# A change to a kernel

A Trainium2 kernel in raw Bass. Each change is traced through the code before it is run; then its result is given, and at the end why.

## The inputs

From the reference program:

~~~python
kernel_name = 'mk_xattn_ffn_d1_seqx_r4_2b2fab'
~~~

The reference program's inputs, by name, type and shape:

~~~text
x: float32 [16, 128, 256]
ctx_1024: float32 [16, 128, 256]
mask_Bx1x1xS2_ik0: int32 [16, 1, 1, 128]
mask_1x1xSxS2_ik0: int32 [1, 1, 128, 128]
L0_xattn_Wq: float32 [256, 256]
L0_xattn_bq: float32 [256]
L0_xattn_Wk: float32 [256, 256]
L0_xattn_bk: float32 [256]
L0_xattn_Wv: float32 [256, 256]
L0_xattn_bv: float32 [256]
L0_ffn_Ws1: float32 [256, 1024]
L0_ffn_bs1: float32 [1024]
L0_ffn_Ws2: float32 [512, 256]
L0_ffn_bs2: float32 [256]
L0_ffn_We1: float32 [12, 256, 1536]
L0_ffn_be1: float32 [12, 1536]
L0_ffn_We2: float32 [12, 768, 256]
L0_ffn_be2: float32 [12, 256]
L0_ffn_Wr: float32 [256, 12]
L0_ffn_br: float32 [12]
~~~

## The kernel

This version passes the check below. Parts that the changes do not touch are left out, as marked.

~~~python
import concourse.bass as bass
from concourse import mybir
P = 128
B, S, D = 16, 128, 256
H, HD = 16, 16
N = B * S
PAIRS = B // 2
E = 12
HR, HS = 3 * D, 2 * D
KC = D // P
TAU = 1.5
EPS = 1e-5
FILL = -1e30
TILES = N // P
SLOTS = (2 * N + (P - 1) * E + (E - 2)) // P
RING = 3
# ... lines 17 to 22 left out
C_ID, C_UP = 0, P
C_LOQ = 2 * P
C_LOB = C_LOQ + 1
C_ROW = C_LOB + 1
# ... lines 27 to 41 stand in the diff
        n = 1
        for k in shape[1:]:
            n *= k
        return n * (2 if dt == bf16 else 4)
    offset_of = {}
    def put(name, shape, dt, where=at):
        t = nc.alloc_sbuf_tensor_at(name, shape, dt, offset=where[0])
        offset_of[name] = where[0]
        where[0] += (size(shape, dt) + 31) // 32 * 32
        return t
    x_all = put("x_all", [P, TILES * D], f32)
    xn2_all = put("xn2_all", [P, TILES * D], f32)
    const = put("const", [P, C_ALL], f32)
    bias_tab = put("bias_tab", [P, D], f32r)
    ident_b = put("ident_b", [P, P], bf16)
    upper_b = put("upper_b", [P, P], bf16)
    ones_b = put("ones_b", [P, P], bf16)
# ... lines 59 to 63 left out
    logits = put("logits", [P, TILES, E], f32)
    xrow = put("xrow", [P, 2, D], f32)
# ... lines 66 to 74 left out
    mv2 = put("mv2", [P, 2, 2], f32)
    ve2 = put("ve2", [P, 2], f32)
# ... lines 77 to 87 stand in the diff
    ring = put("ring", [P, RING, SLOT_W], f32r)
    ring_at = at[0] - RING * SLOT_W * 4
# ... lines 90 to 95 left out
    y_row = put("y_row", [P, 2, D], f32)
# ... lines 97 to 99 left out
    mask_b = put("mask_b", [P, B, S], bf16, own)
    xn2p = put("xn2p", [P, 2, D], f32, own)
# ... lines 102 to 146 left out
    rt = [offset_of["pad_b"]]
    lg = put("lg", [P, TILES, E], f32, rt)
    eq = put("eq", [P, TILES, E], f32, rt)
    pick1 = put("pick1", [P, TILES, E], f32, rt)
    pick2 = put("pick2", [P, TILES, E], f32, rt)
# ... lines 152 to 168 stand in the diff
    up_bias = put("up_bias", [P, RING, 2 * HR], f32, ub)
    assert ub[0] <= nc.sbuf_top and offset_of["up_bias_s"] >= offset_of["up_bias"] + 2 * 2 * HR * 4
    ga = [ring_at + SLOT_W * 4]
    gath = put("gath", [P, TILES, 2, D], f32, ga)
    ident = const[:, C_ID:C_ID + P]
    ps_s = nc.alloc_psum_tensor("ps_s", [P, 4, 512], f32)
    ps_t = nc.alloc_psum_tensor("ps_t", [P, 2, 512], f32)
    ps_o = nc.alloc_psum_tensor("ps_o", [P, 512], f32)
    ps_x = nc.alloc_psum_tensor("ps_x", [P, 512], f32)
    step_bank = [ps_x[:, :], ps_t[:, 1, :]]
    hid_bank = [ps_t[:, 0, 0:D], ps_t[:, 1, 0:D], ps_s[:, 3, 0:D]]
    def sem(name):
        return nc.alloc_semaphore(name)
    const_in, x_in, x_rest_in, ctx_in, wq_in, wk_in, wv_in = map(sem, (
        "const_in", "x_in", "x_rest_in", "ctx_in", "wq_in", "wk_in", "wv_in"))
    bias_in, mask_in, misc_in, zero_out, shared_in = map(sem, (
        "bias_in", "mask_in", "misc_in", "zero_out", "shared_in"))
    consts_ready, masks_ready, w_hi, w_ready, bias_cut_done, bias_ready = map(sem, (
        "consts_ready", "masks_ready", "w_hi", "w_ready", "bias_cut_done", "bias_ready"))
    scores_ready, shifted, maxed, exp_done, pt_ready, pt_copied, pv_done, normed = map(sem, (
# ... lines 189 to 195 stand in the diff
        "xb_ready", "xb_hi", "xb_free", "ln1_var", "ln1_rs", "ln2_var", "ln2_rs", "xn1_ready",
        "xn2_ready", "xn2_saved"))
    vstep, mstep, nstep, ln1_bn, pstep, pstep2, pconv = map(sem, (
        "vstep", "mstep", "nstep", "ln1_bn", "pstep", "pstep2", "pconv"))
# ... lines 200 to 205 stand in the diff
    up_ready = [sem(f"up_ready{i}") for i in range(3)]
    up_copied = [sem(f"up_copied{i}") for i in range(3)]
    first_bias_in, up_bias_in = sem("first_bias_in"), sem("up_bias_in")
    gelu_done = [sem(f"gelu_done{i}") for i in range(3)]
    hid_done = [sem(f"hid_done{i}") for i in range(3)]
    ht_ready = [sem(f"ht_ready{i}") for i in range(3)]
    ht_hi = [sem(f"ht_hi{i}") for i in range(3)]
    ht_lo = [sem(f"ht_lo{i}") for i in range(3)]
    y_ready, y_done, shared_bias_in, sel_down_ready = map(sem, (
        "y_ready", "y_done", "shared_bias_in", "sel_down_ready"))
    y_half = sem("y_half")
    raw1_in, raw2_in, conv_hi, converted = map(sem, ("raw1_in", "raw2_in", "conv_hi", "converted"))
    gathered = [sem(f"gathered{t}") for t in range(TILES)]
    combined, stored = sem("combined"), sem("stored")
# ... lines 220 to 233 stand in the diff
            body(i * 2 + 1, 1, False, False)
# ... lines 235 to 239 left out
    def pieces(routed):
# ... lines 241 to 253 stand in the diff
        def _(sp):
            sp.dma_start(x_all[:, 0:2 * D].rearrange("p (t d) -> p t d", d=D),
                         x_d[0:2 * P, :].rearrange("(t p) d -> p t d", p=P)).then_inc(x_in, 16)
            sp.dma_start(cbuf[:, :, :], ctx_d[0:2 * P, :].rearrange("(t p) d -> p t d", p=P)).then_inc(ctx_in, 16)
            sp.dma_start(wk_raw[:, :, :], wk_d.rearrange("(c p) n -> p c n", p=P)).then_inc(wk_in, 16)
            sp.dma_start(wv_raw[:, :, :], wv_d.rearrange("(c p) n -> p c n", p=P)).then_inc(wv_in, 16)
            sp.dma_start(wq_raw[:, :, :], wq_d.rearrange("(c p) n -> p c n", p=P)).then_inc(wq_in, 16)
# ... lines 261 to 269 left out
            sp.wait_ge(xb_ready, PROJ.index("cT") + 1)
            load_ctx(1)
            sp.wait_ge(w_ready, 3)
            sp.dma_start(stage1[:, 0:W1S].rearrange("p (c n) -> p c n", c=KC),
                         ws1_d.rearrange("(c p) n -> p c n", p=P)).then_inc(shared_in, 16)
            sp.dma_start(stage2[:, 0:W2S].rearrange("p (c n) -> p c n", n=D),
# ... lines 276 to 297 stand in the diff
            with sp.Fori(0, (PAIRS - 4) // 2) as i:
# ... lines 299 to 334 stand in the diff
            sp.wait_ge(stored, 16 * TILES)
        @block.tensor
        def _(pe):
# ... lines 338 to 343 left out
            def step(s, pp, par, idx, bank):
                if not (isinstance(idx, int) and idx < 2):
                    pe.wait_ge(xb_free, idx - 1)
                ps = step_bank[bank]
# ... lines 348 to 363 left out
                else:
                    for b in range(2):
# ... lines 366 to 371 left out
                        last = pe_.matmul(ps[:, b * D:(b + 1) * D], sel_v[:, :], bias_tab[:, :],
# ... lines 373 to 379 stand in the diff
                    last = transposes(ps, xn2p, 2)
                else:
                    for b in range(2):
                        for c in range(KC):
# ... lines 384 to 389 stand in the diff
                if not (isinstance(p, int) and p == 0 and n < 2):
# ... lines 391 to 443 left out
            def pair(p, par, first, last):
                for n in range(4):
# ... lines 446 to 459 stand in the diff
                    if prev:
# ... lines 461 to 488 left out
            def hid_transposes(t, s, i):
# ... lines 490 to 492 left out
                    pe.wait_ge(ht_lo[i], n_before)
# ... lines 494 to 505 stand in the diff
                for i in range(pieces(routed)):
# ... lines 507 to 509 left out
                if not (isinstance(t, int) and t == 0):
                    pe.wait_ge(y_done, t)
                for i in range(pieces(routed)):
                    for c in range(2):
                        a = 2 * w1 + (2 * i + c) * 2 * D
                        first = i == 0 and c == 0
# ... lines 516 to 520 left out
                        pe_.matmul(ps_o[:, 0:D], hTl[i][:, c, :], weights(place, a, D), start=False, stop=False)
# ... lines 522 to 551 stand in the diff
                return pe.value_load(tab_ring[0:1, bass.ds(s, 1)], min_val=0, max_val=RING - 1)
            def expert_ready(s):
# ... lines 554 to 564 stand in the diff
            pe.wait_ge(shifted, UNITS)
            up(0, 0, 0, False, SH)
            out_transposes(B - 1)
# ... lines 568 to 590 stand in the diff
                prev = ring_place(i * TURN)
                for k in range(TURN):
# ... lines 593 to 606 stand in the diff
        @block.scalar
        def _(sc):
            sc.dma_start(const[:, :], const_d).then_inc(const_in, 16)
# ... lines 610 to 618 left out
            def step(s, pp, par, idx, bank):
                ps = step_bank[bank]
# ... lines 621 to 652 left out
            def router(s, idx, bank):
                if s == "r":
                    ps = step_bank[bank]
# ... lines 656 to 669 left out
                step(s, 0, 0, k, k % 2)
# ... lines 671 to 685 stand in the diff
                    next_step()
# ... lines 687 to 725 left out
            def tile(t, s, routed, prev_routed=None, last=False):
                if prev_routed is not None:
                    hid_hi(t - 1, s - 1, 0)
                    hid_hi(t - 1, s - 1, 1)
                gelu(t, s, 0)
                if prev_routed:
                    hid_hi(t - 1, s - 1, 2)
                    pick_down(s - 1)
                if routed:
                    gelu(t, s, 1)
                if not last:
                    x_hi(t + 1, routed)
                gelu(t, s, 2 if routed else 1)
                if prev_routed:
                    y_low(t - 1, s - 1)
# ... lines 741 to 762 left out
        def _(ve):
            own_steps = [0]
            def chain(ins):
                own_steps[0] += 1
                ins.then_inc(vstep, 1)
                ve.wait_ge(vstep, own_steps[0])
# ... lines 769 to 893 left out
                    last.then_inc(ln2_var, 1)
# ... lines 895 to 913 stand in the diff
                    softmax_shift(p * 4 + n, n, next_step if n == 0 and todo else None)
# ... lines 915 to 920 left out
                        ln2_apply(p - 1)
# ... lines 922 to 977 stand in the diff
                                        const[:, C_SLOT:C_SLOT + SLOTS].rearrange("p (s o) -> p s o", o=1).broadcast_to(wide),
                                        over_tiles(cum_e[:, 0:E - 1]), ALU.is_ge))
# ... lines 980 to 985 stand in the diff
                                  ALU.is_equal).then_inc(tables_ready, 1)
# ... lines 987 to 1026 left out
            def tile(t, s, routed, prev_routed=None, last=False, place=None, prev_s=None, par=None, turn=None):
                if routed:
                    place = ve.value_load(tab_ring[0:1, bass.ds(s, 1)], min_val=0, max_val=RING - 1)
                if prev_routed is not None:
                    hid_lo(t - 1, s - 1, 0)
                add_bias(t, s, 0, routed, place)
                if prev_routed is not None:
                    hid_lo(t - 1, s - 1, 1)
                gate(t, s, 0)
                add_bias(t, s, 1, routed, place)
                if prev_routed:
                    hid_lo(t - 1, s - 1, 2)
                if routed:
                    gate(t, s, 1)
                    add_bias(t, s, 2, routed, place)
                if not last:
                    x_lo(t + 1)
                gate(t, s, 2 if routed else 1)
                if prev_routed is not None:
                    y_copy(t - 1, s - 1 if prev_s is None else prev_s, prev_routed, par, turn)
# ... lines 1047 to 1054 left out
            router("l", PAIRS - 1, PAIR_STEPS_END + 1, 1)
# ... lines 1056 to 1071 stand in the diff
            tile(FRONT, 0, True, False, prev_s=FRONT - 1)
            choice_weights()
# ... lines 1074 to 1100 left out
        def _(gp):
# ... lines 1102 to 1131 left out
            SH, PIECE = RING - 1, 512
# ... lines 1133 to 1140 left out
            gp.wait_ge(converted, 1)
            load_raw1(0)
            load_raw2(0)
            def pair(p, par, first, last):
                if not first:
# ... lines 1146 to 1151 stand in the diff
                gp.dma_start(up_bias[:, e % RING, :],
                             bias_d[e, 0:2 * HR].partition_broadcast(P))\
                    .then_inc(up_bias_in if e else first_bias_in, 16)
            def expert(e):
# ... lines 1156 to 1171 left out
                gp.wait_ge(converted, e + 2)
# ... lines 1173 to 1177 left out
            gp.wait_ge(pv_done, 2 * UNITS)
# ... lines 1179 to 1193 stand in the diff
                if e == 2:
                    gp.wait_ge(y_done, FRONT)
                else:
                    done = gp.value_load(tab_cum[0:1, e - RING:e - RING + 1], min_val=1, max_val=SLOTS + FRONT)
                    gp.wait_ge(y_done, done)
# ... lines 1199 to 1207 left out
            gp.wait_ge(raw2_in, 16 * (E + 1))
            gp.wait_ge(up_bias_in, 16 * E)
            convert_down(stage2[:, 0:W2S], ring[:, BACK_PLACE, 2 * W1S:2 * W1S + 2 * W2S], 2 * E + 4).then_inc(converted, 1)
            gp.wait_ge(y_done, FRONT + SLOTS)
            for par in range(2):
                gp.wait_ge(y_out[par], 16 * ((SLOTS + 1 - par) // 2))
            for t in range(TILES):
# ... lines 1215 to 1221 stand in the diff
    import concourse.bacc as bacc
# ... lines 1223 to 1249 left out
    c[:, C_LOB] = np.arange(P) >= ROWS
# ... lines 1251 to 1256 stand in the diff
        "pad": arr("mask_Bx1x1xS2_ik0").reshape(B * S).astype(np.int32),
# ... lines 1258 to 1269 left out
~~~

## The check

Each version is built for the chip and then run in the instruction-level simulator with its race detector on. The run must end, and the outputs must be finite and agree with the reference within bounds. A version can fail by a data race, a semaphore race, a deadlock, NaN or inf, wrong values, a read of memory that it has not written, or a refusal by the build. The simulator fills memory that was never written with NaN and refuses most reads of bytes that still belong to an earlier tile.

## Change 1, to the kernel above

~~~diff
--- before.py
+++ after.py
@@ -27,15 +27,17 @@
 C_RANK = C_ROW + 1
 C_SLOT = C_RANK + E
 C_STEP = C_SLOT + SLOTS
-C_ALL = C_STEP + E - 1
+C_REGION = C_STEP + E - 1
+C_ALL = C_REGION + E
+REGION = N
+REGIONS = E + 1
 def build(nc, x_d, ctx_d, pad_d, sub_d, wq_d, wk_d, wv_d, bq_d, bk_d, bias_d, tab_d, ws1_d, ws2_d, w1_d,
           w2_d, wr_d, br_d, const_d, out_d):
     f32, f32r = mybir.dt.float32, mybir.dt.float32r
     bf16, i32 = mybir.dt.bfloat16, mybir.dt.int32
     ALU, ACT, AX = mybir.AluOpType, mybir.ActivationFunctionType, mybir.AxisListType
     vec, act, pool, pe_ = nc.vector, nc.scalar, nc.gpsimd, nc.tensor
-    xn2_dram = nc.dram_tensor("xn2_dram", (N, D), f32, kind="Internal").ap()
-    rows_in = nc.dram_tensor("rows_in", (SLOTS * P, D), f32, kind="Internal").ap()
+    rows_in = nc.dram_tensor("rows_in", (REGIONS * REGION, D), f32, kind="Internal").ap()
     rows_out = nc.dram_tensor("rows_out", (SLOTS * P, D), f32, kind="Internal").ap()
     at = [((nc.sbuf_base + 63) // 64) * 64]
     def size(shape, dt):
@@ -77,11 +79,13 @@
     rs2 = put("rs2", [P, 2], f32)
     w_top = put("w_top", [P, 2, TILES], f32)
     idx_top = put("idx_top", [P, 2, TILES], i32)
+    idx_out = put("idx_out", [P, 2, TILES], i32)
     top = put("top", [P, 2, TILES], f32)
     ex = put("ex", [P, TILES], f32)
     tab_ring = put("tab_ring", [P, SLOTS], i32)
     tab_need = put("tab_need", [P, SLOTS], i32)
     tab_cum = put("tab_cum", [P, E], i32)
+    tab_row = put("tab_row", [P, SLOTS], i32)
     sel_ind = put("sel_ind", [P, SLOTS], f32)
     stage1 = put("stage1", [P, W1R], f32)
     stage2 = put("stage2", [P, W2R], f32)
@@ -152,17 +156,20 @@
     chosen = put("chosen", [P, TILES, E], bf16, rt)
     pos = put("pos", [P, TILES, E], f32, rt)
     best = put("best", [P, TILES], f32, rt)
+    before_b = put("before_b", [P, 2, E], bf16, rt)
+    before_f = put("before_f", [P, E], f32, rt)
+    assert rt[0] <= offset_of["mask_b"]
     cnt_i = put("cnt_i", [P, E], i32, rt)
     cnt_s = put("cnt_s", [P, E], i32, rt)
     tiles_e = put("tiles_e", [P, E], f32, rt)
     cum_e = put("cum_e", [P, E], f32, rt)
     base_e = put("base_e", [P, E], f32, rt)
-    rank_sb = put("rank_sb", [P, (TILES + 1) * E], f32, rt)
     ones_e = put("ones_e", [P, E], f32, rt)
     past = put("past", [P, SLOTS, E - 1], f32, rt)
     past2 = put("past2", [P, SLOTS, E - 1], f32, rt)
     slot_e = put("slot_e", [P, SLOTS], f32, rt)
     slot_r = put("slot_r", [P, SLOTS], f32, rt)
+    slot_f = put("slot_f", [P, SLOTS], f32, rt)
     assert rt[0] <= nc.sbuf_top
     assert rt[0] <= offset_of["up_bias_s"]
     ub = [offset_of["pad_b"]]
@@ -189,7 +196,6 @@
         "scores_ready", "shifted", "maxed", "exp_done", "pt_ready", "pt_copied", "pv_done", "normed"))
     ot_copied, ot_ready = sem("ot_copied"), sem("ot_ready")
     added, idents_ready, setup_ready = sem("added"), sem("idents_ready"), sem("setup_ready")
-    ranks_copied = sem("ranks_copied")
     router_in = sem("router_in")
     v_ones = sem("v_ones")
     xb_ready, xb_hi, xb_free, ln1_var, ln1_rs, ln2_var, ln2_rs, xn1_ready, xn2_ready, xn2_saved = map(sem, (
@@ -200,6 +206,7 @@
     zero_ready = sem("zero_ready")
     chosen_ready, ranks_ready, tables_ready, rows_ready, scattered, ex_ready, gap_ready = map(sem, (
         "chosen_ready", "ranks_ready", "tables_ready", "rows_ready", "scattered", "ex_ready", "gap_ready"))
+    out_rows_ready = sem("out_rows_ready")
     xt_ready, xt_hi, xt_lo = map(sem, ("xt_ready", "xt_hi", "xt_lo"))
     xrow_in = [sem("xrow_in0"), sem("xrow_in1")]
     y_out = [sem("y_out0"), sem("y_out1")]
@@ -220,14 +227,23 @@
     PLAN = [["cT", "xT", "k0"], ["v", "k1"], ["r", "q0"], ["q1", "l"]]
     PROJ = [s for unit in PLAN for s in unit if s not in "rl"]
     HI = [s for s in PROJ if s != "v"]
-    def steps(n, first, last):
-        return [s for s in PLAN[n] if (s not in "rl" or not first) and (s in "rl" or not last)]
+    BATCHES = ((0, 8), (8, 12), (12, 16))
+    BATCH_OF = {PAIRS - 3: 0, PAIRS - 1: 1}
+    def batch_in(p):
+        return BATCH_OF.get(p) if isinstance(p, int) else None
+    def steps(p, n, first, last):
+        plan = [s for s in PLAN[n] if (s not in "rl" or not first) and (s in "rl" or not last)]
+        return ["n"] + plan if n == 2 and batch_in(p) is not None else plan
     def before(p, n, k, first, last):
         base = len(PROJ) if first else 9 * p + 5
-        return base + sum(len(steps(m, first, last)) for m in range(n)) + k
+        if isinstance(p, int):
+            base += sum(1 for q in BATCH_OF if q < p)
+        return base + sum(len(steps(p, m, first, last)) for m in range(n)) + k
+    def bank_of(p, par, n, k, first, last):
+        return before(p if isinstance(p, int) else par, n, k, first, last) % 2
     def index_of(s, p, first, last):
         n = [s in unit for unit in PLAN].index(True)
-        return before(p, n, steps(n, first, last).index(s), first, last)
+        return before(p, n, steps(p, n, first, last).index(s), first, last)
     def each_pair(eng, body):
         body(0, 0, True, False)
         with eng.Fori(0, (PAIRS - 4) // 2) as i:
@@ -241,13 +257,13 @@
         return (HR if routed else HS) // D
     def nth(t, s, i):
         return t if i < 2 else s
-    BACK = 5
+    BACK = 8
     FRONT = TILES - BACK
     B0 = FRONT + SLOTS
     BACK_PLACE = E % RING
     ROUTED_IN = 2
-    RANKS_AT = 256
-    PAIR_STEPS_END = 9 * (PAIRS - 1) + 5 + 2
+    FILLS, FILL_ROWS = 8, REGIONS * REGION // (8 * P)
+    PAIR_STEPS_END = 9 * (PAIRS - 1) + 5 + 2 + len(BATCH_OF)
     block = nc.Block()
     with block:
         @block.sync
@@ -276,22 +292,21 @@
                          ws2_d.rearrange("(c p) n -> p c n", p=P)).then_inc(shared_in, 16)
             sp.dma_start(up_bias_s[:, :],
                          bias_d[SHARED_ROW, 0:2 * HS].partition_broadcast(P)).then_inc(shared_bias_in, 16)
+            def fill(c):
+                sp.dma_start(rows_in[bass.ds(c * FILL_ROWS * P, FILL_ROWS * P), :]
+                             .rearrange("(p r) d -> p (r d)", p=P).rearrange("p (r n) -> p r n", n=2 * D),
+                             y_row[:, :, :].rearrange("p (o t) d -> p o (t d)", o=1).broadcast_to([P, FILL_ROWS // 2, 2 * D]))\
+                    .then_inc(zero_out, 16)
             sp.wait_ge(zero_ready, 1)
-            sp.dma_start(rows_in.rearrange("(s p) d -> p s d", p=P),
-                         y_row[:, 0:1, :].broadcast_to([P, SLOTS, D])).then_inc(zero_out, 16)
+            fill(0)
             def save_xn2(q):
                 sp.wait_ge(xn2_ready, q + 1)
                 sp.dma_start(xn2_all[:, bass.ds(q * 2 * D, 2 * D)], xn2p[:, :, :].rearrange("p t d -> p (t d)")).then_inc(xn2_saved, 16)
-                sp.dma_start(xn2_dram[bass.ds(q * 2 * P, 2 * P), :].rearrange("(t p) d -> p t d", p=P),
-                             xn2p[:, :, :]).then_inc(xn2_saved, 16)
-            def load_row(src, t, s, par):
-                if not (isinstance(t, int) and t < 2):
-                    sp.wait_ge(xt_ready, t - 1)
-                sp.dma_start(xrow[:, par, :], src[bass.ds(s * P, P), :]).then_inc(xrow_in[par], 16)
             def pair(p, par, first, last):
                 if not last:
                     sp.wait_ge(xb_ready, index_of("cT", p, first, last) + 1)
                     load_ctx(p + 2)
+                    fill(p + 1)
                 if not first:
                     save_xn2(p - 1)
             pair(0, 0, True, False)
@@ -299,36 +314,33 @@
                 pair(i * 2 + 1, 1, False, False)
                 pair(i * 2 + 2, 0, False, False)
             pair(PAIRS - 3, 1, False, False)
-            save_xn2(PAIRS - 3)
-            save_xn2(PAIRS - 2)
-            sp.wait_ge(xn2_saved, 32)
-            load_row(xn2_dram, 0, 0, 0)
-            load_row(xn2_dram, 1, 1, 1)
-            save_xn2(PAIRS - 1)
-            sp.wait_ge(xn2_saved, 32 * PAIRS)
-            assert FRONT % 2 == 1
-            load_row(xn2_dram, 2, 2, 0)
-            with sp.Fori(1, FRONT // 2) as i:
-                for k in range(2):
-                    load_row(xn2_dram, i * 2 + (k + 1), i * 2 + (k + 1), 1 - k)
+            fill(FILLS - 1)
+            for q in range(PAIRS - 3, PAIRS):
+                save_xn2(q)
+            def row_of(s):
+                return sp.value_load(tab_row[0:1, bass.ds(s, 1)], min_val=0, max_val=(REGIONS * REGION // P - 1) * P)
+            def load_slot(s, par):
+                row = row_of(s)
+                if not (isinstance(s, int) and s < 2):
+                    sp.wait_ge(xt_ready, s + (FRONT - 1))
+                sp.dma_start(xrow[:, par, :], rows_in[bass.ds(row, P), :]).then_inc(xrow_in[par], 16)
+            def store_y(s, par):
+                sp.wait_ge(y_done, s + (FRONT + 1))
+                sp.dma_start(rows_out[bass.ds(s * P, P), :], y_row[:, par, :]).then_inc(y_out[par], 16)
+            sp.wait_ge(xn2_saved, 16 * PAIRS)
+            sp.wait_ge(tables_ready, 1)
             sp.wait_ge(scattered, 16 * 2 * TILES)
-            def store_y(s, par):
-                sp.wait_ge(y_done, FRONT + s + 1)
-                sp.dma_start(rows_out[bass.ds(s * P, P), :], y_row[:, par, :]).then_inc(y_out[par], 16)
-            def load_slot(s, par):
-                load_row(rows_in, s + FRONT, s, (par + FRONT) % 2)
             for s in range(3):
                 load_slot(s, s % 2)
             assert (SLOTS - 3) % 2 == 0
             with sp.Fori(0, (SLOTS - 3) // 2) as i:
                 for k in range(2):
-                    s = i * 2 + (3 + k)
-                    load_slot(s, (3 + k) % 2)
+                    load_slot(i * 2 + (3 + k), (3 + k) % 2)
                     store_y(i * 2 + k, k)
-            for i in range(BACK):
-                load_row(xn2_dram, B0 + i, FRONT + i, (B0 + i) % 2)
-                if i < 3:
-                    store_y(SLOTS - 3 + i, (SLOTS - 3 + i) % 2)
+            sp.wait_ge(xt_ready, B0 - 1)
+            sp.dma_start(xrow[:, SLOTS % 2, :], xn2_all[:, FRONT * D:(FRONT + 1) * D]).then_inc(xrow_in[SLOTS % 2], 16)
+            for i in range(3):
+                store_y(SLOTS - 3 + i, (SLOTS - 3 + i) % 2)
             for t in range(TILES):
                 sp.wait_ge(combined, 2 * (t + 1))
                 sp.dma_start(out_d[t * P:(t + 1) * P, :], x_all[:, t * D:(t + 1) * D]).then_inc(stored, 16)
@@ -373,7 +385,7 @@
                                           start=False, stop=True)
                 last.then_inc(xb_ready, 1)
             def router(s, q, idx, bank):
-                pe.wait_ge(xb_free, idx - (0 if isinstance(idx, int) and idx == PAIR_STEPS_END + 1 else 1))
+                pe.wait_ge(xb_free, idx - (0 if isinstance(idx, int) and idx in (PAIR_STEPS_END - 1, PAIR_STEPS_END + 1) else 1))
                 ps = step_bank[bank]
                 if s == "r":
                     pe.wait_ge(xn2_ready, q + 1)
@@ -384,6 +396,22 @@
                             last = pe_.matmul(ps[:, b * E:(b + 1) * E], xn2T[:, c, b * P:(b + 1) * P], wr[:, c, :],
                                               start=c == 0, stop=c == KC - 1)
                 last.then_inc(xb_ready, 1)
+            def ranks(ps, batch):
+                t0, t1 = BATCHES[batch]
+                out = ps[:, 0:(t1 - t0) * E]
+                pe_.matmul(out, upper_b[:, :], chosen[:, t0:t1, :].rearrange("p t e -> p (t e)"), start=True, stop=False)
+                if batch:
+                    pe_.matmul(out.rearrange("p (t e) -> p t e", e=E), ones_b[:, :],
+                               before_b[:, batch - 1:batch, :].broadcast_to([P, t1 - t0, E]), start=False, stop=False)
+                for j in range(t0, t1 - 1):
+                    k = t1 - 1 - j
+                    last = pe_.matmul(out[:, (j + 1 - t0) * E:].rearrange("p (t e) -> p t e", e=E), ones_b[:, :],
+                                      chosen[:, j:j + 1, :].broadcast_to([P, k, E]), start=False, stop=j == t1 - 2)
+                return last
+            def rank_step(idx, bank, batch):
+                pe.wait_ge(xb_free, idx - 1)
+                pe.wait_ge(chosen_ready, batch + 1)
+                ranks(step_bank[bank], batch).then_inc(xb_ready, 1)
             def scores(p, par, n):
                 b, u = n // 2, n % 2
                 U = p * 4 + n
@@ -446,14 +474,16 @@
                     if n == 0:
                         pe.wait_ge(xb_free, before(p, 0, 0, first, last))
                     scores(p, par, n)
-                    rest = list(enumerate(steps(n, first, last)))
+                    rest = list(enumerate(steps(p, n, first, last)))
                     prev = not (first and n == 0)
                     pn, ppar, pbatch = (n - 1) % 4, par if n else 1 - par, p * 2 + (n - 1) // 2
                     def next_step():
                         if rest:
                             k, st = rest.pop(0)
-                            idx, bank = before(p, n, k, first, last), before(par, n, k, first, last) % 2
-                            if st in ("r", "l"):
+                            idx, bank = before(p, n, k, first, last), bank_of(p, par, n, k, first, last)
+                            if st == "n":
+                                rank_step(idx, bank, batch_in(p))
+                            elif st in ("r", "l"):
                                 router(st, p - 1, idx, bank)
                             else:
                                 step(st, p + 1, 1 - par, idx, bank)
@@ -494,12 +524,18 @@
                 for c in range(2):
                     last = pe_.transpose(hid_bank[i][:, c * P:(c + 1) * P], ag[i][:, 0, c * P:(c + 1) * P], ident)
                 last.then_inc(ht_ready[i], 1)
-            def x_transposes(t, par, turn):
+            def x_slot(t, par, turn):
                 pe.wait_ge(xrow_in[par], (turn + 1) * 16)
-                if not (isinstance(t, int) and t == 0):
+                pe.wait_ge(xt_lo, t)
+                for c in range(KC):
+                    last = pe_.transpose(ps_x[:, c * P:(c + 1) * P], xrow[:, par, c * P:(c + 1) * P], ident)
+                last.then_inc(xt_ready, 1)
+            def x_shared(t, at):
+                pe.wait_ge(xn2_saved, 16 * (at // 2 + 1))
+                if t:
                     pe.wait_ge(xt_lo, t)
                 for c in range(KC):
-                    last = pe_.transpose(ps_x[:, c * P:(c + 1) * P], xrow[:, par, c * P:(c + 1) * P], ident)
+                    last = pe_.transpose(ps_x[:, c * P:(c + 1) * P], xn2_all[:, at * D + c * P:at * D + (c + 1) * P], ident)
                 last.then_inc(xt_ready, 1)
             def down(t, s, routed, place):
                 w1 = W1R if routed else W1S
@@ -522,30 +558,26 @@
                 sel = sel_down if routed else sel_s
                 pe_.matmul(ps_o[:, 0:D], sel[:, :], bias_tab[:, :], start=False, stop=True)\
                     .then_inc(y_ready, 1)
-            def ranks():
-                out = ps_x[:, RANKS_AT:RANKS_AT + (TILES + 1) * E]
-                pe.wait_ge(chosen_ready, 1)
-                pe.wait_ge(xt_lo, ROUTED_IN + 2)
-                pe_.matmul(out[:, 0:TILES * E], upper_b[:, :], chosen[:, :, :].rearrange("p t e -> p (t e)"),
-                           start=True, stop=False)
-                for j in range(TILES - 1):
-                    k = TILES - 1 - j
-                    pe_.matmul(out[:, (j + 1) * E:TILES * E].rearrange("p (t e) -> p t e", e=E), ones_b[:, :],
-                               chosen[:, j:j + 1, :].broadcast_to([P, k, E]), start=False, stop=j == TILES - 2)
-                for j in range(TILES):
-                    last = pe_.matmul(out[:, TILES * E:(TILES + 1) * E], ones_b[:, :], chosen[:, j, :],
-                                      start=j == 0, stop=j == TILES - 1)
+            def last_ranks():
+                pe.wait_ge(chosen_ready, len(BATCHES))
+                bank = ps_s[:, 3, :]
+                t0, t1 = BATCHES[-1]
+                ranks(bank, len(BATCHES) - 1)
+                out = bank[:, (t1 - t0) * E:(t1 - t0 + 1) * E]
+                pe_.matmul(out, ones_b[:, :], before_b[:, len(BATCHES) - 2, :], start=True, stop=False)
+                for j in range(t0, t1):
+                    last = pe_.matmul(out, ones_b[:, :], chosen[:, j, :], start=False, stop=j == t1 - 1)
                 last.then_inc(ranks_ready, 1)
-            def tile(t, s, routed, place, prev, prev_routed=None, last=False, par=None, turn=None):
+            def tile(t, s, routed, place, prev, prev_routed=None, shared_next=None, slot_next=None):
                 for i in range(3):
                     if prev is not None and i < pieces(prev_routed):
                         hid_transposes(t - 1, s - 1, i)
                     if i < pieces(routed):
                         up(t, s, i, routed, place)
-                if not last:
-                    if par is None:
-                        par, turn = (t + 1) % 2, (t + 1) // 2
-                    x_transposes(t + 1, par, turn)
+                if shared_next is not None:
+                    x_shared(t + 1, shared_next)
+                if slot_next is not None:
+                    x_slot(t + 1, *slot_next)
                 if prev is not None:
                     down(t - 1, s - 1, prev_routed, prev)
             def ring_place(s):
@@ -554,11 +586,11 @@
                 need = pe.value_load(tab_need[0:1, bass.ds(s, 1)], min_val=2, max_val=E + 1)
                 pe.wait_ge(converted, need)
             SH = RING - 1
-            TURN_S, TURN = 4, 6
+            TURN = 6
             assert PAIR_STEPS_END % 2 == 0
             prob_transposes(UNITS - 1, 3, 0)
             pe.wait_ge(xb_free, PAIR_STEPS_END - 1)
-            x_transposes(0, 0, 0)
+            x_shared(0, 0)
             prob_transposes(UNITS - 1, 3, 1)
             values(UNITS - 1, 3, 1, B - 1)
             pe.wait_ge(converted, 1)
@@ -568,23 +600,18 @@
             up(0, 0, 1, False, SH)
             router("r", PAIRS - 1, PAIR_STEPS_END, 0)
             router("l", PAIRS - 1, PAIR_STEPS_END + 1, 1)
-            x_transposes(1, 1, 0)
+            x_shared(1, 1)
             pe.wait_ge(xb_free, PAIR_STEPS_END + 2)
-            for s in range(1, ROUTED_IN + 1):
-                tile(s, s, False, SH, SH, False)
-            ranks()
-            pe.wait_ge(ranks_copied, 1)
-            assert (FRONT - 1 - ROUTED_IN) % TURN_S == 0
-            with pe.Fori(0, (FRONT - 1 - ROUTED_IN) // TURN_S) as i:
-                for k in range(TURN_S):
-                    s = i * TURN_S + (k + 1 + ROUTED_IN)
-                    t1 = k + 2 + ROUTED_IN
-                    tile(s, s, False, SH, SH, False, par=t1 % 2, turn=i * (TURN_S // 2) + t1 // 2)
+            for s in range(1, FRONT):
+                tile(s, s, False, SH, SH, False, shared_next=s + 1 if s + 1 < FRONT else None,
+                     slot_next=(0, 0) if s + 1 == FRONT else None)
+                if s == ROUTED_IN:
+                    last_ranks()
             pe.wait_ge(tables_ready, 1)
             pe.wait_ge(first_bias_in, 16)
             place = ring_place(0)
             expert_ready(0)
-            tile(FRONT, 0, True, place, SH, False)
+            tile(FRONT, 0, True, place, SH, False, slot_next=(1, 0))
             turns = (SLOTS - 1) // TURN
             assert turns * TURN == SLOTS - 1
             with pe.Fori(0, turns) as i:
@@ -593,14 +620,13 @@
                     s = i * TURN + (k + 1)
                     place = ring_place(s)
                     expert_ready(s)
-                    t1 = k + 2 + FRONT
-                    tile(s + FRONT, s, True, place, prev, True, par=t1 % 2, turn=i * (TURN // 2) + t1 // 2)
+                    tile(s + FRONT, s, True, place, prev, True, slot_next=(k % 2, i * (TURN // 2) + (k + 2) // 2))
                     prev = place
             prev = ring_place(SLOTS - 1)
             pe.wait_ge(converted, E + 2)
-            tile(B0, SLOTS, False, BACK_PLACE, prev, True)
-            for i in range(1, BACK):
-                tile(B0 + i, 0, False, BACK_PLACE, BACK_PLACE, False, i == BACK - 1)
+            for i in range(BACK):
+                tile(B0 + i, SLOTS if i == 0 else 0, False, BACK_PLACE, BACK_PLACE if i else prev, i == 0,
+                     shared_next=FRONT + i + 1 if i + 1 < BACK else None)
             hid_transposes(B0 + BACK - 1, 0, 0)
             hid_transposes(B0 + BACK - 1, 0, 1)
             down(B0 + BACK - 1, 0, False, BACK_PLACE)
@@ -671,15 +697,15 @@
             def pair(p, par, first, last):
                 for n in range(4):
                     U = p * 4 + n - 1
-                    rest = list(enumerate(steps(n, first, last)))
+                    rest = list(enumerate(steps(p, n, first, last)))
                     prev = not (first and n == 0)
                     def next_step():
                         if rest:
                             k, st = rest.pop(0)
-                            idx, bank = before(p, n, k, first, last), before(par, n, k, first, last) % 2
+                            idx, bank = before(p, n, k, first, last), bank_of(p, par, n, k, first, last)
                             if st in "rl":
                                 router(st, idx, bank)
-                            else:
+                            elif st != "n":
                                 step(st, p + 1, 1 - par, idx, bank)
                     if prev:
                         prob_copy(U, 0)
@@ -895,19 +921,69 @@
             def ln2_apply(q):
                 ve.wait_ge(ln2_rs, q + 1)
                 if not (isinstance(q, int) and q == 0):
-                    ve.wait_ge(xn2_saved, q * 32)
+                    ve.wait_ge(xn2_saved, q * 16)
                 for b in range(2):
                     last = vec.tensor_scalar(xn2p[:, b, :], x_all[:, bass.ds((q * 2 + b) * D, D)], mv2[:, b, 0:1],
                                              rs2[:, b:b + 1], ALU.subtract, ALU.mult)
                 last.then_inc(xn2_ready, 1)
+            rank = const[:, C_RANK:C_RANK + E].rearrange("p (o e) -> p o e", o=1)
+            region = const[:, C_REGION:C_REGION + E].rearrange("p (o e) -> p o e", o=1)
+            def choose(k, batch):
+                t0, t1 = BATCHES[batch]
+                shape = [P, t1 - t0, E]
+                l, q, b = lg[:, t0:t1, :], eq[:, t0:t1, :], best[:, t0:t1]
+                pick = (pick1, pick2)[k][:, t0:t1, :]
+                order = rank.broadcast_to(shape)
+                def over_experts(a):
+                    return a.rearrange("p (t o) -> p t o", o=1).broadcast_to(shape)
+                if k == 0:
+                    chain(vec.tensor_scalar(l, logits[:, t0:t1, :], 1.0 / TAU, None, ALU.mult))
+                chain(vec.tensor_reduce(top[:, k, t0:t1], l, AX.X, ALU.max))
+                chain(vec.tensor_tensor(q, l, over_experts(top[:, k, t0:t1]), ALU.is_equal))
+                chain(vec.tensor_tensor(q, q, order, ALU.mult))
+                chain(vec.tensor_reduce(b, q, AX.X, ALU.max))
+                chain(vec.tensor_tensor(pick, order, over_experts(b), ALU.is_equal))
+                if k == 0:
+                    chain(vec.scalar_tensor_tensor(l, pick, FILL, l, ALU.mult, ALU.add))
+                else:
+                    last = vec.tensor_tensor(ex[:, t0:t1], top[:, 1, t0:t1], top[:, 0, t0:t1], ALU.subtract)
+                    if batch == len(BATCHES) - 1:
+                        last.then_inc(gap_ready, 1)
+                    if batch:
+                        chain(vec.tensor_reduce(before_f[:, :], chosen[:, 0:t0, :].rearrange("p t e -> p e t"),
+                                                AX.X, ALU.add))
+                        vec.tensor_copy(before_b[:, batch - 1, :], before_f[:, :])
+                    vec.tensor_tensor(chosen[:, t0:t1, :], pick1[:, t0:t1, :], pick2[:, t0:t1, :], ALU.add)\
+                        .then_inc(chosen_ready, 1)
+            def positions(ps, batch):
+                t0, t1 = BATCHES[batch]
+                return vec.tensor_tensor(pos[:, t0:t1, :], ps[:, 0:(t1 - t0) * E].rearrange("p (t e) -> p t e", e=E),
+                                         region.broadcast_to([P, t1 - t0, E]), ALU.add)
+            def row_numbers(batch):
+                t0, t1 = BATCHES[batch]
+                for k, pick in enumerate((pick1, pick2)):
+                    chain(vec.tensor_tensor(eq[:, t0:t1, :], pos[:, t0:t1, :], pick[:, t0:t1, :], ALU.mult))
+                    chain(vec.tensor_reduce(best[:, t0:t1], eq[:, t0:t1, :], AX.X, ALU.add))
+                    last = vec.tensor_copy(idx_top[:, k, t0:t1], best[:, t0:t1])
+                    if k == 0:
+                        chain(last)
+                    else:
+                        last.then_inc(rows_ready, 1)
+            def rank_step(idx, bank, batch):
+                ve.wait_ge(xb_ready, idx + 1)
+                positions(step_bank[bank], batch).then_inc(xb_free, 1)
+                ve.wait_ge(xb_free, idx + 1)
+                row_numbers(batch)
             def pair(p, par, first, last):
                 for n in range(4):
-                    todo = list(enumerate(steps(n, first, last)))
+                    todo = list(enumerate(steps(p, n, first, last)))
                     def next_step():
                         k, st = todo.pop(0)
                         idx = before(p, n, k, first, last)
-                        bank = before(par, n, k, first, last) % 2
-                        if st in ("r", "l"):
+                        bank = bank_of(p, par, n, k, first, last)
+                        if st == "n":
+                            rank_step(idx, bank, batch_in(p))
+                        elif st in ("r", "l"):
                             router(st, p - 1, idx, bank)
                         else:
                             step(st, p + 1, 1 - par, idx, (p + 1) * len(HI) + (HI.index(st) if st in HI else 0), bank)
@@ -922,56 +998,47 @@
                     if n == 2 and further:
                         ln1_stats(p + 2)
                     if n == 2:
+                        if batch_in(p) is not None:
+                            next_step()
                         norm(p, 0)
                     while todo:
                         next_step()
                     if n == 0 and not first:
                         norm(p - 1, 1)
+                    if n < 2 and batch_in(p) is not None:
+                        choose(n, batch_in(p))
                     if n == 3 and further:
                         ve.wait_ge(xb_ready, index_of("xT", p, first, last) + 1)
                         ln1_apply(p + 2)
             each_pair(ve, pair)
-            three, wide = [P, TILES, E], [P, SLOTS, E - 1]
-            def over_experts(a):
-                return a.rearrange("p (t o) -> p t o", o=1).broadcast_to(three)
+            wide = [P, SLOTS, E - 1]
             def over_tiles(a):
                 return a.rearrange("p (o e) -> p o e", o=1).broadcast_to(wide)
-            rank = const[:, C_RANK:C_RANK + E].rearrange("p (o e) -> p o e", o=1).broadcast_to(three)
-            def choose(k, pick):
-                if k == 0:
-                    chain(vec.tensor_scalar(lg[:, :, :], logits[:, :, :], 1.0 / TAU, None, ALU.mult))
-                chain(vec.tensor_reduce(top[:, k, :], lg[:, :, :], AX.X, ALU.max))
-                chain(vec.tensor_tensor(eq[:, :, :], lg[:, :, :], over_experts(top[:, k, :]), ALU.is_equal))
-                chain(vec.tensor_tensor(eq[:, :, :], eq[:, :, :], rank, ALU.mult))
-                chain(vec.tensor_reduce(best[:, :], eq[:, :, :], AX.X, ALU.max))
-                chain(vec.tensor_tensor(pick[:, :, :], rank, over_experts(best[:, :]), ALU.is_equal))
-                if k == 0:
-                    chain(vec.scalar_tensor_tensor(lg[:, :, :], pick[:, :, :], FILL, lg[:, :, :], ALU.mult, ALU.add))
-                else:
-                    vec.tensor_tensor(ex[:, :], top[:, 1, :], top[:, 0, :], ALU.subtract).then_inc(gap_ready, 1)
-                    vec.tensor_tensor(chosen[:, :, :], pick1[:, :, :], pick2[:, :, :], ALU.add).then_inc(chosen_ready, 1)
+            def out_rows():
+                shape = [P, TILES, E]
+                chain(vec.tensor_tensor(base_e[:, :], cum_e[:, :], tiles_e[:, :], ALU.subtract))
+                chain(vec.scalar_tensor_tensor(base_e[:, :], base_e[:, :], float(P), const[:, C_REGION:C_REGION + E],
+                                               ALU.mult, ALU.subtract))
+                chain(vec.tensor_tensor(pos[:, :, :], pos[:, :, :],
+                                        base_e[:, :].rearrange("p (o e) -> p o e", o=1).broadcast_to(shape), ALU.add))
+                for k, pick in enumerate((pick1, pick2)):
+                    chain(vec.tensor_tensor(eq[:, :, :], pos[:, :, :], pick[:, :, :], ALU.mult))
+                    chain(vec.tensor_reduce(best[:, :], eq[:, :, :], AX.X, ALU.add))
+                    last = vec.tensor_copy(idx_out[:, k, :], best[:, :])
+                    if k == 0:
+                        chain(last)
+                    else:
+                        last.then_inc(out_rows_ready, 1)
             def first_rows():
                 ve.wait_ge(ranks_ready, 1)
-                vec.tensor_copy(rank_sb[:, :], ps_x[:, RANKS_AT:RANKS_AT + (TILES + 1) * E]).then_inc(ranks_copied, 1)
+                t0, t1 = BATCHES[-1]
+                positions(ps_s[:, 3, :], len(BATCHES) - 1)
+                chain(vec.tensor_scalar(cnt_i[:, :], ps_s[:, 3, (t1 - t0) * E:(t1 - t0 + 1) * E], float(P - 1), None, ALU.add))
+                row_numbers(len(BATCHES) - 1)
                 vec.memset(ones_e[:, :], 1.0)
-                ve.wait_ge(ranks_copied, 1)
-                chain(vec.tensor_scalar(cnt_i[:, :], rank_sb[:, TILES * E:], float(P - 1), None, ALU.add))
                 chain(vec.tensor_scalar(cnt_s[:, :], cnt_i[:, :], 7, None, ALU.logical_shift_right))
                 chain(vec.tensor_scalar(tiles_e[:, :], cnt_s[:, :], 1.0, None, ALU.max))
                 chain(vec.tensor_tensor_scan(cum_e[:, :], ones_e[:, :], tiles_e[:, :], 0.0, ALU.mult, ALU.add))
-                chain(vec.tensor_tensor(base_e[:, :], cum_e[:, :], tiles_e[:, :], ALU.subtract))
-                chain(vec.tensor_scalar(base_e[:, :], base_e[:, :], float(P), None, ALU.mult))
-            def row_numbers(k, pick):
-                if k == 0:
-                    chain(vec.tensor_tensor(pos[:, :, :], rank_sb[:, 0:TILES * E].rearrange("p (t e) -> p t e", e=E),
-                                            base_e[:, :].rearrange("p (o e) -> p o e", o=1).broadcast_to(three), ALU.add))
-                chain(vec.tensor_tensor(eq[:, :, :], pos[:, :, :], pick[:, :, :], ALU.mult))
-                chain(vec.tensor_reduce(best[:, :], eq[:, :, :], AX.X, ALU.add))
-                last = vec.tensor_copy(idx_top[:, k, :], best[:, :])
-                if k == 0:
-                    chain(last)
-                else:
-                    last.then_inc(rows_ready, 1)
             def tile_tables():
                 vec.tensor_scalar(tab_cum[:, :], cum_e[:, :], float(FRONT), None, ALU.add)
                 chain(vec.tensor_tensor(past[:, :, :],
@@ -980,6 +1047,13 @@
                 chain(vec.tensor_reduce(slot_e[:, :], past[:, :, :], AX.X, ALU.add))
                 chain(vec.tensor_tensor(past2[:, :, :], past[:, :, :], over_tiles(const[:, C_STEP:C_STEP + E - 1]), ALU.mult))
                 chain(vec.tensor_reduce(slot_r[:, :], past2[:, :, :], AX.X, ALU.add))
+                chain(vec.tensor_tensor(past2[:, :, :], past[:, :, :], over_tiles(tiles_e[:, 0:E - 1]), ALU.mult))
+                chain(vec.tensor_reduce(slot_f[:, :], past2[:, :, :], AX.X, ALU.add))
+                chain(vec.scalar_tensor_tensor(slot_f[:, :], slot_f[:, :], -1.0, const[:, C_SLOT:C_SLOT + SLOTS],
+                                               ALU.mult, ALU.add))
+                chain(vec.scalar_tensor_tensor(slot_f[:, :], slot_e[:, :], float(REGION // P), slot_f[:, :],
+                                               ALU.mult, ALU.add))
+                vec.tensor_scalar(tab_row[:, :], slot_f[:, :], float(P), None, ALU.mult)
                 vec.tensor_copy(tab_ring[:, :], slot_r[:, :])
                 vec.tensor_scalar(tab_need[:, :], slot_e[:, :], 2.0, None, ALU.add)
                 vec.tensor_scalar(sel_ind[:, :], slot_e[0:P, :], const[0:P, C_ROW:C_ROW + 1], None,
@@ -1056,16 +1130,15 @@
             gate(0, 0, 1)
             x_lo(1)
             ve.wait_ge(xb_free, PAIR_STEPS_END + 2)
-            choose(0, pick1)
+            choose(0, len(BATCHES) - 1)
             tile(1, 1, False, False)
-            choose(1, pick2)
+            choose(1, len(BATCHES) - 1)
             for s in range(2, ROUTED_IN + 1):
                 tile(s, s, False, False)
             first_rows()
-            row_numbers(0, pick1)
-            row_numbers(1, pick2)
             tile(ROUTED_IN + 1, ROUTED_IN + 1, False, False)
             tile_tables()
+            out_rows()
             with ve.Fori(ROUTED_IN + 2, FRONT) as s:
                 tile(s, s, False, False)
             ve.wait_ge(tables_ready, 1)
@@ -1146,6 +1219,24 @@
                     rstd(ln2_var, ln2_rs, mv2, ve2, rs2, p - 1, pstep2)
                 if not last and not (isinstance(p, int) and p + 2 >= PAIRS):
                     rstd(ln1_var, ln1_rs, mv1, ve1, rs1, p + 2, pstep)
+                if isinstance(p, int) and p == PAIRS - 2:
+                    gp.wait_ge(zero_out, 16 * FILLS)
+                    gp.wait_ge(xn2_saved, 16 * 4)
+                    gp.wait_ge(rows_ready, 1)
+                    for t in range(0, 4):
+                        scatter(t)
+                if last:
+                    for t in range(4, 8):
+                        scatter(t)
+                    gp.wait_ge(xn2_saved, 16 * 6)
+                    gp.wait_ge(rows_ready, 2)
+                    for t in range(8, 12):
+                        scatter(t)
+            def scatter(t):
+                for k in range(2):
+                    gp.indirect_dma_start(
+                        out=rows_in, out_offset=bass.IndirectOffsetOnAxis(ap=idx_top[:, k, t:t + 1], axis=0),
+                        in_=xn2_all[:, t * D:(t + 1) * D], in_offset=None).then_inc(scattered, 16)
             each_pair(gp, pair)
             rstd(ln2_var, ln2_rs, mv2, ve2, rs2, PAIRS - 1, pstep2)
             def load_up_bias(e):
@@ -1179,15 +1270,12 @@
             gp.wait_ge(normed, B)
             gp.wait_ge(xb_free, PAIR_STEPS_END + 2)
             expert(0)
-            gp.wait_ge(rows_ready, 1)
-            gp.wait_ge(zero_out, 16)
-            gp.wait_ge(xn2_saved, 32 * PAIRS)
-            for t in range(TILES):
-                for k in range(2):
-                    gp.indirect_dma_start(
-                        out=rows_in, out_offset=bass.IndirectOffsetOnAxis(ap=idx_top[:, k, t:t + 1], axis=0),
-                        in_=xn2_all[:, t * D:(t + 1) * D], in_offset=None).then_inc(scattered, 16)
+            gp.wait_ge(xn2_saved, 16 * PAIRS)
+            gp.wait_ge(rows_ready, len(BATCHES))
+            for t in range(12, TILES):
+                scatter(t)
             gp.wait_ge(tables_ready, 1)
+            gp.wait_ge(out_rows_ready, 1)
             load_up_bias(0)
             expert(1)
             for e in range(2, E):
@@ -1215,7 +1303,7 @@
                 for k in range(2):
                     gp.indirect_dma_start(
                         out=gath[:, t, k, :], out_offset=None, in_=rows_out,
-                        in_offset=bass.IndirectOffsetOnAxis(ap=idx_top[:, k, t:t + 1], axis=0))\
+                        in_offset=bass.IndirectOffsetOnAxis(ap=idx_out[:, k, t:t + 1], axis=0))\
                         .then_inc(gathered[t], 16)
 def kernel(**inputs):
     import numpy as np
@@ -1251,6 +1339,7 @@
     c[:, C_ROW] = np.arange(P) % ROWS
     c[:, C_RANK:C_RANK + E] = E - np.arange(E)
     c[:, C_SLOT:C_SLOT + SLOTS] = np.arange(SLOTS)
+    c[:, C_REGION:C_REGION + E] = np.arange(E) * REGION
     c[:, C_STEP:C_STEP + E - 1] = (np.arange(E - 1) + 1) % RING - np.arange(E - 1) % RING
     arrays = {
         "x": arr("x").reshape(N, D), "ctx": arr("ctx_1024").reshape(N, D),
~~~

### Trace

1. Hunks in order.
- Constants: C_REGION, REGION=2048, REGIONS=13; `xn2_dram` goes and `rows_in` grows.
- SBUF: `idx_out`, `tab_row`, `before_b`, `before_f`, `slot_f` added; `rank_sb` removed.
- Semaphores: `ranks_copied` removed, `out_rows_ready` added.
- `BATCHES`, `steps`, `before`, `bank_of`; BACK=8; FILLS.
- SP: eight fills, one save per pair, `load_slot` through `tab_row`, one SBUF-to-SBUF load.
- PE: `ranks`, `rank_step`, `x_slot`, `x_shared`, `last_ranks`; front and back loops.
- ACT skips "n". VE chooses in batches and adds `out_rows` and table lines.
- Pool scatters early and gathers through `idx_out`.

2. Sizes. SLOTS = (4096+1524+10)//128 = 43, FRONT = 8, B0 = 51. `rows_in` has 26624 rows and FILL_ROWS = 26, so 8*26*128 = 26624 covers it exactly. Each fill has destination [128,13,512] and a broadcast source of the same shape. Calls are fill(0), fill(p+1) for p=0..5, and fill(7): eight. Pool waits 128, a full total, so no partial DMA count is trusted.

3. Who zeros the source? The old fill read only `y_row[:, 0:1, :]`; the new one reads both halves. The write that raises `zero_ready` is left out, so whether it covers both halves stays open. Nothing printed shows a half memset. The first routed y copy comes after `scattered`, itself behind 128 on `zero_out`.

4. Step numbering. Pair 0 has 7 steps from 7, ending at 14 = 9*1+5. Pair 5 starts at 50: cT50 xT51 k0 52, v53 k1 54, n55 r56 q0 57, q1 58 l59. Pair 6 starts at 54+5+1 = 60 and ends at 69. Pair 7 has n69, r70, l71, ending at 72 = PAIR_STEPS_END, which is even. Loop pairs 1 to 4 add no batch, so parity from `before(par,...)` still agrees (p=3 gives 32, par=1 gives 14, both even). Integer p uses its own index, and PE, ACT and VE share `bank_of`.

5. Is `xn2T` complete before l at 71, directly after r? The router waits `idx` for PAIR_STEPS_END-1 = 71, so r70 has been freed. In pair 5, l59 waits 58, beyond r56. Closed.

6. Rank step 55, bank 1: PE waits `xb_free` 54 and `chosen_ready` 1. Step 57 reuses the bank after `xb_free` 56, which the read in `positions` raises. VE waits 56 before `row_numbers`, so pos has landed. ACT passes over "n" through `elif st != "n"`.

7. Does moving "n" before `norm(p, 0)` make a cycle? Its inputs are `chosen`, made at the end of n=1, and a free bank. Norm waits for values that PE makes from the previous unit. The printed PE order shows no demand for this norm ahead of "n"; part of that body is left out. No cycle follows from the printed lines.

8. Batch data. At pair 5 routers q=0..3 are finished, giving tiles 0..7. At pair 7 q=4,5 are finished, giving 8..11. The rest waits 74 on `xb_free`. `before_f` reduces chosen[0:t0] behind several chained operations; the copy to `before_b` precedes the chosen write carrying the increment on VE's strict FIFO. Per-partition counts are at most 12, exact in bf16; the ones matmul sums them across partitions. Batch 0 runs j=0..6, batch 1 j=8..10, batch 2 j=12..14.

9. Overlay at `pad_b`, now used during attention: 4*768+384+768+64+64+64 = 4416 bytes, asserted to end before `mask_b`. The pad input is needed to form the mask, before scores. The full overlay is 4416+384+3840+576 = 9216, against 9728 before. Growth outside is a few hundred bytes. `up_bias` overwrites it only after `tables_ready` and the new `out_rows_ready`.

10. `last_ranks` writes ps_s bank 3. Shared tiles have two pieces, so hid_bank[2] is idle; final scores were consumed before the last values. Its second `start=True` clears the whole bank's bits, as the Trainium skill's PSUM page states, but not the data, and the rank group is already finished. The count group continues alone in columns 48..59. VE reads after `ranks_ready`; the first routed hidden transpose follows `tables_ready`, hence those reads.

11. Row arithmetic. Expert e uses e*2048 plus rank, with at most 2048 tokens. Slot row = (slot_e*16 + slot - passed tiles)*128. The extreme is 176+42-11 = 207, times 128 = 26496, exactly the `value_load` bound. `base_e*128 - region` added to pos gives the packed `rows_out` row. `slot_f` is chained through each read. Integer values are exact in fp32.

12. Saves now add 16 per pair. `ln2_apply(q)` waits q*16, so the next save cannot issue before the previous landed; waits 64 and 96 therefore mean pairs 0..3 and 0..5. Scatters 0..7 and 8..11 fit those. Pool's wait for `rows_ready` 2 comes after rstd for pair 6, which VE needs for pair 7. The later rstd for pair 7 supplies nothing to that rank step. No deadlock.

13. xrow handover. Slots 0 and 1 wait turns 0 and 0. s=1 prefetches slot 2 with (0,1); s=42 has k=5, i=6 and uses (1,21), waiting 22*16. Odd slots 1..41 are 21 loads plus the back load: 22. SP waits `xt_ready` 50, after slot 41 at t=49 was read. `load_slot(s)` waits s+7, the read of slot s-2. Back tiles then take xn2 tiles 9..15.

14. Are x_shared reads ordered? at=0,1 waits 16, at=7 waits 64, and later ones wait up to 128. ps_x reuse waits `xt_lo`, and router l's wait at 73 frees r before `x_shared(1,1)`. SP waits `tables_ready` before `tab_row`, and `scattered` 512 before `rows_in`. Those gates also separate fills and scatters from loads.

15. Weighing: the riskiest access is `load_slot` through `tab_row`, closed by `sp.wait_ge(tables_ready, 1)` and `sp.wait_ge(scattered, 16 * 2 * TILES)`. What remains open is the zeroing of the second half of `y_row` and the unseen ACT front loop with FRONT=8. No printed line leads to a failure; the forecast is a pass.

Verdict before the run: it passes the check (chance of passing: 77 in 100).

### Result

The version passed the check. It also gave the right result on a Trainium2 chip.

## Why change 1 passed

A near version failed with a data race:

~~~text
RaceCondition: Single-core race (core 0)
READ(xn2T_136) without proper synchronization with prior op WRITE(xn2T_136) which is Activation instruction #210, but this READ is only synchronized with Activation instructions through #209.
Prior Instruction I-4865 : ACT Activation wait:S[xb_free]>=70 out=[dt.float32@xn2T_136_set:[[512, 128], [1, 512]]] in=[dt.float32@ps_x_set:[[512, 128], [1, 512]], 0, 1, 0] func=ActivationFunctionType.Identity  update:S[xb_free]++1
[cut]
~~~

From that version to this one (the hunks that bear on the fault; 9 others are left out):

~~~diff
--- before.py
+++ after.py
@@ -384,5 +386,5 @@
                 last.then_inc(xb_ready, 1)
             def router(s, q, idx, bank):
-                pe.wait_ge(xb_free, idx - (0 if isinstance(idx, int) and idx == PAIR_STEPS_END + 1 else 1))
+                pe.wait_ge(xb_free, idx - (0 if isinstance(idx, int) and idx in (PAIR_STEPS_END - 1, PAIR_STEPS_END + 1) else 1))
                 ps = step_bank[bank]
                 if s == "r":
~~~

The easiest place to break is the last pair's router, where "n", "r" and "l" take steps 69, 70 and 71 (`PAIR_STEPS_END` is 72). "r" puts transposes into `ps_x`, ScalarE copies them to `xn2T` and raises `xb_free`. "l" reads `xn2T` in its matmuls. As `xb_free` counts finished steps, "r" at 70 is done only at 71.

The near version exempted only `PAIR_STEPS_END + 1`, so "l" at 71 waited for 70. Its message fits. The write of `xn2T` from `ps_x` waits `S[xb_free]>=70` and is ScalarE instruction #210, while the read is ordered only through #209. The reader is not named; it is likely the "l" matmul of step 71. `idx in (PAIR_STEPS_END - 1, PAIR_STEPS_END + 1)` raises that wait to 71.

The rule comes from code and message: a consumer must wait for the count that its producer's increment makes, unless something else already orders it after that write. The skill overview adds that engines are ordered only by semaphores.

The other pairs, and the step pair 72/73, are covered differently. In pair 5 "r" is 56 and "l" waits 58; steps 72/73 had the exemption already. The kernel before the change had "r" at 68 and "l" waiting 68. What ordered it is not printed, likely a left-out wait between the two units.

The trace in hindsight. The forecast was right. Step 5 decided it: it asked whether `xn2T` is complete before "l" at 71, and closed it with the wait for 71 that the near version lacked. Step 15 ranked `load_slot` as the riskiest access instead, which the near run does not bear out.



Step 3 left open whether both halves of `y_row` are zeroed; the simulator pass speaks against a read of unwritten data there. Step 7 rested partly on left-out PE lines, and step 15 on the unseen ScalarE front loop with `FRONT` 8; the pass settles that these end and agree in the simulator. The chip result was right too, which does not by itself prove that every order is enforced.

To carry over. When a step is inserted into a numbered pipeline whose waits use `idx - 1`, check each place where a consumer directly follows its producer, and recompute any exemption tied to a literal step number.
